# A change to a kernel

A Trainium2 kernel in Tile. Each change is traced through the code before it is run; then its result is given, and at the end why.

## The inputs

From the reference program:

~~~python
kernel_name = 'mk_cond_seq_d4_seqx_r4_7ec04a'
~~~

The reference program's inputs, by name, type and shape:

~~~text
x: float32 [4, 512, 256]
condB_gatescore: float32 [4]
itok_B_0_15: int32 [4]
itok_B_0_7: int32 [4]
itok_B_34_63: int32 [4]
fside_Bx16xSxS_0: float32 [4, 16, 512, 512]
mask_Bx1xSxS_bk0: bool [4, 1, 512, 512]
L0_cond_Wq: float32 [256, 256]
L0_cond_bq: float32 [256]
L0_cond_Wk: float32 [256, 256]
L0_cond_bk: float32 [256]
L0_cond_Wv: float32 [256, 256]
L0_cond_bv: float32 [256]
L0_cond_Wo: float32 [256, 256]
L0_cond_bo: float32 [256]
L0_cond_W1: float32 [256, 1024]
L0_cond_b1: float32 [1024]
L0_cond_W2: float32 [1024, 256]
L0_cond_b2: float32 [256]
L0_cond_gamma1: float32 [256]
L0_cond_beta1: float32 [256]
L0_cond_gamma2: float32 [256]
L0_cond_beta2: float32 [256]
L1_cond_down_W: float32 [64, 256]
L1_cond_down_b: float32 [64]
L1_cond_up_W: float32 [256, 64]
L1_cond_up_b: float32 [256]
L1_cond_expert_W: float32 [16, 64, 64]
L1_cond_expert_b: float32 [16, 64]
L1_cond_domain_emb: float32 [16, 64]
L1_cond_ln_gamma: float32 [256]
L1_cond_ln_beta: float32 [256]
L2_cond_Wi: float32 [8, 256, 1024]
L2_cond_bi: float32 [8, 1024]
L2_cond_Wo: float32 [8, 1024, 256]
L2_cond_bo: float32 [8, 256]
L2_cond_gamma: float32 [8, 256]
L2_cond_beta: float32 [8, 256]
L3_cond_W_ada: float32 [256, 512]
L3_cond_b_ada: float32 [512]
L3_cond_Wq: float32 [256, 256]
L3_cond_bq: float32 [256]
L3_cond_Wk: float32 [256, 256]
L3_cond_bk: float32 [256]
L3_cond_Wv: float32 [256, 256]
L3_cond_bv: float32 [256]
L3_cond_Wo: float32 [256, 256]
L3_cond_bo: float32 [256]
L3_cond_W1: float32 [256, 1024]
L3_cond_b1: float32 [1024]
L3_cond_W2: float32 [1024, 256]
L3_cond_b2: float32 [256]
L3_cond_g2: float32 [256]
L3_cond_beta2: float32 [256]
~~~

## The kernel

This version passes the check below. Parts that the changes do not touch are left out, as marked.

~~~python
import math
from contextlib import ExitStack
import numpy as np
import concourse.bass as bass
import concourse.tile as tile
from concourse import mybir
from concourse.masks import make_identity
from concourse._compat import with_exitstack
F32 = mybir.dt.float32
F32R = mybir.dt.float32r
BF16 = mybir.dt.bfloat16
I32 = mybir.dt.int32
U8 = mybir.dt.uint8
# ... lines 14 to 16 left out
B, T, D, H, DH, FF = 4, 512, 256, 16, 16, 1024
P = 128
NT = T // P
KT = D // P
FC = FF // P
# ... lines 22 to 28 stand in the diff
    nc = tc.nc
    sb = ctx.enter_context(tc.tile_pool(name="sb", bufs=1))
    psp = ctx.enter_context(tc.tile_pool(name="psp", bufs=1, space=bass.MemoryType.PSUM))
    drp = ctx.enter_context(tc.tile_pool(name="drp", bufs=1, space=bass.MemoryType.DRAM))
    cnt = [0]
    MARKS.clear()
    def mark(l):
        MARKS.append((nc.get_next_instruction_name(), l))
    def uid(s):
        cnt[0] += 1
        return f"{s}_{cnt[0]}"
    def st(shape, dt, tag, bufs=1):
        return sb.tile(shape, dt, tag=tag, name=uid(tag), bufs=bufs)
    def pt(shape, tag, bufs):
        return psp.tile(shape, F32, tag=tag, name=uid(tag), bufs=bufs)
    def mm_bank():
        return pt([P, 512], "mm", 2)
    ident = st([P, P], F32, "ident")
# ... lines 47 to 52 stand in the diff
    nc.gpsimd.memset(mhalf, -0.5)
    cmask = st([P, T], BF16, "cmask")
    nc.gpsimd.memset(cmask, 0.0)
    nc.gpsimd.affine_select(
        cmask[:, T - P :], cmask[:, T - P :], [[-1, P]], ALU.is_ge, NEG, base=0, channel_multiplier=1
# ... lines 58 to 62 left out
    def row_bcast(src, n, tag, bufs=1):
# ... lines 64 to 66 left out
    def split(hi, lo, src):
        nc.vector.tensor_copy(hi, src)
        nc.vector.tensor_tensor(lo, src, hi.bitcast(F32), ALU.subtract)
    def dh(ap):
        return ap.rearrange("p (h d) -> p d h", d=DH)
    def mm3(o, l, r, start, stop):
        nc.tensor.matmul(o, l[0], r[0], start=start, stop=False)
        nc.tensor.matmul(o, l[0], r[1], start=False, stop=False)
        nc.tensor.matmul(o, l[1], r[0], start=False, stop=stop)
# ... lines 76 to 82 stand in the diff
            hook(rv)
        if gamma is not None:
            for kk in range(k):
                nc.vector.tensor_scalar(
                    rv[:, kk], rv[:, kk], gamma[:, kk : kk + 1], 1.0 if scale is None else scale, ALU.mult, ALU.mult
                )
        elif scale is not None:
            nc.vector.tensor_scalar(rv, rv, scale, None, ALU.mult)
        hi = st([P, k, n], F32R, tag + "h")
        lo = st([P, k, n], F32R, tag + "l")
# ... lines 93 to 111 left out
        ps = mm_bank()
# ... lines 113 to 117 left out
    def fold_row(rv, k, beta, bias_b, tag):
        ps = mm_bank()
        for kk in range(k):
            nc.tensor.matmul(
                ps[:, :D], beta[:, kk : kk + 1].to_broadcast([P, P]), rv[:, kk, :], start=kk == 0, stop=kk == k - 1
            )
        o = st([P, D], F32, tag)
        nc.vector.tensor_tensor(o, ps[:, :D], bias_b, ALU.add)
        return o
    def spill(b):
        xs = drp.tile([T, D], F32, tag="xs", name=uid("xs"), bufs=4)
# ... lines 129 to 135 stand in the diff
        s6 = st([P, NT, 6], F32, "s6", 2)
        mv = st([P, NT, 2], F32, "mv", 3)
        for i in range(NT):
            nc.vector.bn_stats(s6[:, i], x[:, i])
            nc.vector.bn_aggr(mv[:, i], s6[:, i])
        ve = st([P, NT], F32, "ve", 2)
        nc.vector.tensor_scalar(ve, mv[:, :, 1], eps, None, ALU.add)
# ... lines 143 to 151 stand in the diff
    def ln_affine(h, x, eps, gam, bet):
        mv, rs = ln_stats(x, eps)
# ... lines 154 to 160 stand in the diff
            ps = mm_bank()
            for i in range(NT):
# ... lines 163 to 169 stand in the diff
        nc.gpsimd.memset(v, 0.0)
# ... lines 171 to 177 stand in the diff
            for f in range(KT):
                ps = mm_bank()
                for k in range(KT):
                    mm3(ps, sl(w, slice(None), k, slice(f * P, (f + 1) * P)), sl(hT, slice(None), k), k == 0, k == KT - 1)
                hml = st([P, 3, T], BF16, "qk", 2)
                r1 = st([P, T], F32, "g", 2)
                nc.scalar.activation(hml[:, 0], ps, AF.Identity, bias=bcol[:, f : f + 1])
                nc.vector.scalar_tensor_tensor(r1, ps, bcol[:, f : f + 1], hml[:, 0], ALU.add, ALU.subtract)
# ... lines 186 to 191 stand in the diff
        for i in range(NT):
            ps = mm_bank()
# ... lines 194 to 278 stand in the diff
            if hh % 2 == 1:
# ... lines 280 to 366 stand in the diff
        for x, k in enumerate(k_list):
# ... lines 368 to 378 stand in the diff
                for i in range(2):
                    o = acc[:, i]
                    ts_ = slice(i * P, (i + 1) * P)
                    beg, end = c == 0 and i == 0, c == FC - 1
# ... lines 383 to 425 stand in the diff
            def hook(rv):
                r["b"] = fold_cols(rv, beta, I[f"{pre}_b{c}"], f"A_fb{c}", sc or 1.0, c != "v")
            Wd[c] = load_w(w2d(I[f"{pre}_W{c}"], KT), KT, D, f"A_W{c}", gamma, sc, hook, c != "v")
            Wd["b" + c] = r["b"]
        bvf = r["b"]
        def hooko(rv):
            r["o"] = fold_row(rv, KT, bvf, bo, "A_fbo")
        Wd["o"] = load_w(w2d(I[f"{pre}_Wo"], KT), KT, D, "A_Wo", None, None, hooko)
        Wd["bo"] = r["o"]
# ... lines 435 to 441 stand in the diff
                hook(rv, n)
# ... lines 443 to 451 stand in the diff
                nc.vector.tensor_scalar(r2, r2, scale2, None, ALU.mult)
            w2.append((st([P, FC // 2, D], F32R, "F2h", 2), st([P, FC // 2, D], F32R, "F2l", 2)))
# ... lines 454 to 460 stand in the diff
            for f in range(4):
                for kk in range(KT):
                    nc.tensor.matmul(
                        ps[:, f : f + 1], rv[:, kk, f * P : (f + 1) * P], beta[:, kk : kk + 1],
                        start=kk == 0, stop=kk == KT - 1,
# ... lines 466 to 521 stand in the diff
        for k in range(KT):
            nc.tensor.transpose(ps[:, k * A : (k + 1) * A], dw[:, k * P : (k + 1) * P], ident[:A, :A])
        dwt = st([P, KT, A], F32, "g", 2)
# ... lines 525 to 531 stand in the diff
        for k in range(KT):
            nc.tensor.transpose(ps[:A, k * P : (k + 1) * P], uw[:, k], ident)
        uwt = st([A, D], F32, "g", 2)
        nc.scalar.copy(uwt, ps[:A, :D])
        W1["up"] = (st([A, D], F32R, "uwh"), st([A, D], F32R, "uwl"))
        split(*W1["up"], uwt)
# ... lines 538 to 557 left out
        for b in range(B):
# ... lines 559 to 566 left out
            we = st([A, A], F32, "we", 1)
            nc.vector.tensor_scalar(we, ident[:A, :A], inv[:, b : b + 1], None, ALU.mult)
            nc.vector.scalar_tensor_tensor(we, ps[:A, :A], val[:, b : b + 1], we, ALU.mult, ALU.add)
            pair = (st([A, A], F32R, f"weh{b}"), st([A, A], F32R, f"wel{b}"))
            split(*pair, we)
            bb = st([A, 1], F32, f"ebb{b}")
# ... lines 573 to 582 stand in the diff
        g = st([P, T], F32, "g", 2)
# ... lines 584 to 590 stand in the diff
        gh2 = st([P, T], F32R, "gh", 2)
# ... lines 592 to 614 stand in the diff
            I["L2_cond_Wi"][dsl].rearrange("e (k p) n -> p (e k) n", p=P),
            I["L2_cond_Wo"][dsl].rearrange("e (k p) n -> p (e k) n", p=P),
            None,
        )
        b1 = st([P, FC], F32, "E_b1", 2)
        nc.sync.dma_start(b1, I["L2_cond_bi"][dsl].rearrange("e (n p) -> p (e n)", p=P))
# ... lines 621 to 639 stand in the diff
        ids = st([P, B], I32, "ids3")
        nc.sync.dma_start(ids, I["itok_B_34_63"].partition_broadcast(P))
        tf = st([P, B], F32, "tf")
        nc.vector.tensor_copy(tf, ids)
        q0 = st([P, B], F32, "q0")
        qh = st([P, B], BF16, "q0h")
# ... lines 646 to 657 left out
        nf = st([P, B], F32, "nf")
# ... lines 659 to 662 left out
        for n in range(2):
# ... lines 664 to 674 left out
            nc.vector.tensor_tensor(y, y, nf, ALU.add)
            nc.vector.tensor_scalar(y, y, 3.14159, -3.14159, ALU.min, ALU.max)
            nc.scalar.activation(s[:, n], y, AF.Sin)
        th = st([P, 2, B], F32, "th3")
        nc.scalar.activation(th, s, AF.Tanh, scale=0.5)
        nc.vector.tensor_scalar(th, th, 0.5, 0.5, ALU.mult, ALU.add)
# ... lines 681 to 687 stand in the diff
        nc.sync.dma_start(bb, I["L3_cond_b_ada"].partition_broadcast(P))
        ps = mm_bank()
        for k in range(KT):
            nc.tensor.matmul(ps, W3["emb"][:, k, b : b + 1].to_broadcast([P, P]), wa[:, k], start=k == 0, stop=k == KT - 1)
        ss = st([P, 2, D], F32, "z", 1)
        nc.vector.tensor_tensor(ss.rearrange("p n d -> p (n d)"), ps, bb, ALU.add)
# ... lines 694 to 770 stand in the diff
                               "gamma1", "beta1", "gamma2", "beta2")],
    *[f"L1_cond_{n}" for n in ("down_W", "down_b", "up_W", "up_b", "expert_W", "expert_b", "domain_emb",
                               "ln_gamma", "ln_beta")],
    *[f"L2_cond_{n}" for n in ("Wi", "bi", "Wo", "bo", "gamma", "beta")],
    *[f"L3_cond_{n}" for n in ("W_ada", "b_ada", "Wq", "bq", "Wk", "bk", "Wv", "bv", "Wo", "bo", "W1", "b1",
                               "W2", "b2", "g2", "beta2")],
]
def kernel(**inputs):
# ... lines 779 to 781 left out
    half = D // 2
    arrays = {n: np.ascontiguousarray(inputs[n]) for n in _INS}
    arrays["mask_Bx1xSxS_bk0"] = arrays["mask_Bx1xSxS_bk0"].view(np.int32)
    arrays["freqs"] = np.exp(
        np.arange(half, dtype=np.float32) * np.float32(-math.log(10000.0) / (half - 1))
    ).astype(np.float32)
    I = {}
    feed = {}
    for n, a in arrays.items():
        feed[f"in_{n}_dram"] = a
        I[n] = nc.dram_tensor(f"in_{n}_dram", a.shape, mybir.dt.from_np(a.dtype), kind="ExternalInput").ap()
    out = nc.dram_tensor("out_0_dram", (B, T, D), F32, kind="ExternalOutput").ap()
    with tile.TileContext(nc) as tc:
        kernel_body(tc, I, out)
    r = run_bass_kernel_spmd(nc, [feed], core_ids=[0])
    return r.results[0]["out_0_dram"]
~~~

## The check

Each version is built for the chip and then run in the instruction-level simulator with its race detector on. The run must end, and the outputs must be finite and agree with the reference within bounds. A version can fail by a data race, a semaphore race, a deadlock, NaN or inf, wrong values, a read of memory that it has not written, or a refusal by the build. The simulator fills memory that was never written with NaN and refuses most reads of bytes that still belong to an earlier tile. Tile gives a tile its slot at its first write; tiles of one tag take their slots in the order in which the code first writes them, while other ready work may be reordered; a deadlock over slots is found when the kernel is built.

## Change 1, to the kernel above

~~~diff
--- before.py
+++ after.py
@@ -22,7 +22,8 @@
 A = 64
 NEG = -1.0e30
 LOOK, LAG = 3, 2
-AHEAD = 0
+CLAG = 22
+BURST = 4
 MARKS = []
 @with_exitstack
 def kernel_body(ctx, tc, I, out):
@@ -47,6 +48,8 @@
     make_identity(nc, ident)
     negid = st([P, P], BF16, "negid")
     nc.scalar.mul(negid, ident, NEG)
+    identb = st([P, P], BF16, "identb")
+    nc.vector.tensor_copy(identb, ident)
     one1 = st([1, 1], F32, "one1")
     nc.gpsimd.memset(one1, 1.0)
     mhalf = st([P, NT], F32, "mhalf")
@@ -76,7 +79,7 @@
     def sl(pair, *idx):
         return tuple(t[idx] for t in pair)
     def load_w(src, k, n, tag, gamma=None, scale=None, hook=None, perm=False):
-        raw = st([P, 1024], F32, "wst", 2)
+        raw = st([P, 1024], F32, "wst", 1)
         rv = raw[:, : k * n].rearrange("p (k n) -> p k n", n=n)
         nc.sync.dma_start(rv, src)
         if hook is not None:
@@ -129,7 +132,7 @@
         nc.sync.dma_start(xs.rearrange("(i p) d -> p i d", p=P), X[b])
         X[b] = xs
     def fetch(b):
-        x = st([P, NT, D], F32, "X", 3)
+        x = st([P, NT, D], F32, "X", 2)
         nc.sync.dma_start(x, X[b].rearrange("(i p) d -> p i d", p=P))
         X[b] = x
     def ln_stats(x, eps):
@@ -143,9 +146,10 @@
         rs = st([P, NT], F32, "rs", 3)
         nc.gpsimd.tensor_tensor(rs, ve, mhalf, ALU.pow)
         return mv, rs
-    def ln_plain(x, eps):
+    def ln_plain(x, eps, h=None):
         mv, rs = ln_stats(x, eps)
-        h = st([P, NT, D], F32, "act", 2)
+        if h is None:
+            h = st([P, NT, D], F32, "act", 3)
         for i in range(NT):
             nc.gpsimd.tensor_scalar(h[:, i], x[:, i], mv[:, i, 0:1], rs[:, i : i + 1], ALU.subtract, ALU.mult)
         return h
@@ -154,7 +158,7 @@
         for i in range(NT):
             nc.vector.scalar_tensor_tensor(h[:, i], x[:, i], mv[:, i, 0:1], gam, ALU.subtract, ALU.mult)
             nc.vector.scalar_tensor_tensor(h[:, i], h[:, i], rs[:, i : i + 1], bet, ALU.mult, ALU.add)
-    def trans_split(h):
+    def trans_split(h, r):
         hi = st([P, KT, T], F32R, "hTh", 2)
         lo = st([P, KT, T], F32R, "hTl", 2)
         for k in range(KT):
@@ -163,7 +167,8 @@
                 nc.tensor.transpose(ps[:, i * P : (i + 1) * P], h[:, i, k * P : (k + 1) * P], ident)
             nc.scalar.copy(hi[:, k], ps)
             nc.vector.tensor_tensor(lo[:, k], ps, hi[:, k].bitcast(F32), ALU.subtract)
-        return hi, lo
+            yield 0.43, False
+        r.append((hi, lo))
     vaug = []
     for j in range(2):
         v = st([P, NT, 18, 17], F32, f"vaug{j}")
@@ -171,7 +176,7 @@
         nc.gpsimd.memset(v[:, :, 0:16, 16:17], 1.0)
         vaug.append(v)
     vcount = [0]
-    def qkv(hT, W):
+    def qkv(hT, W, res):
         scr = []
         for n, (w, bcol) in enumerate(((W["q"], W["bq"]), (W["k"], W["bk"]))):
             s = drp.tile([3, D, T], BF16, tag=f"scr{n}", name=uid("scr"), bufs=2)
@@ -186,6 +191,7 @@
                 nc.gpsimd.tensor_scalar(hml[:, 1], r1, 1.0, None, ALU.mult)
                 nc.vector.tensor_tensor(hml[:, 2], r1, hml[:, 1], ALU.subtract)
                 nc.sync.dma_start(s[:, f * P : (f + 1) * P, :].rearrange("c p t -> p c t"), hml)
+                yield 1.28, False
             scr.append(s)
         va = vaug[vcount[0] % 2]
         vcount[0] += 1
@@ -194,85 +200,129 @@
             for k in range(KT):
                 mm3(ps[:, :D], sl(hT, slice(None), k, slice(i * P, (i + 1) * P)), sl(W["v"], slice(None), k), k == 0, k == KT - 1)
             nc.scalar.copy(va[:, i, 0:16, 0:16], ps[:, :D].rearrange("p (h d) -> p h d", d=DH))
-        return scr[0], scr[1], va
+            yield 0.64, False
+        res.append((scr[0], scr[1], va))
     kstk = []
-    for j in range(2):
+    for j in range(3):
         k_ = st([99, 4, T], BF16, f"kst{j}")
         nc.gpsimd.memset(k_[96:99], 1.0)
         kstk.append(k_)
     kcount = [0]
     def load_stack(qs, ks, g):
-        qst = st([99, 4, T], BF16, "qst", 2)
-        kst = kstk[kcount[0] % 2]
+        qst = st([99, 4, T], BF16, "qst", 3)
+        kst = kstk[kcount[0] % 3]
         kcount[0] += 1
         qv, kv = (z.rearrange("c (d h) t -> (c d) h t", h=H)[:, 4 * g : 4 * g + 4] for z in (qs, ks))
+        for r0, n in ((0, 48), (48, 32), (80, 16)):
+            nc.sync.dma_start(kst[r0 : r0 + n], kv[:n])
         for r0, c in ((0, 0), (16, 0), (32, 0), (48, 1), (64, 1), (80, 2)):
             nc.sync.dma_start(qst[r0 : r0 + 16], qv[16 * c : 16 * c + 16])
-        for r0, n in ((0, 48), (48, 32), (80, 16)):
-            nc.sync.dma_start(kst[r0 : r0 + n], kv[:n])
         return qst, kst
-    def normalise(av, g, ctxt):
-        avs = st([P, T], F32, "avs", 1)
-        nc.scalar.copy(avs, av)
-        ps = pt([P, 512], "pt", 2)
-        for i in range(NT):
-            nc.tensor.transpose(ps[:, i * P : (i + 1) * P], avs[:, i * P : (i + 1) * P], ident)
-        pv = ps.rearrange("p (i h e) -> p i h e", i=NT, h=4)
-        rc = st([P, NT, 4, 1], F32, "rc", 2)
-        nc.vector.reciprocal(rc, pv[:, :, :, 16:17])
-        for i in range(NT):
+    class Attention:
+        look = LOOK
+        def __init__(self, b, qkva):
+            self.b = b
+            self.qkva = qkva
+            self.nf = self.nb = 0
+            self.late = []
+            self.stk, self.PT = {}, {}
+            self.av = None
+        def begin(self):
+            self.qs, self.ks, va = self.qkva[self.b]
+            self.vf = va.rearrange("p i h e -> p i (h e)")
+            self.ctxt = st([P, NT, D], F32, "ctx", 1)
+        def ready(self):
+            return self.b in self.qkva
+        def front(self):
+            if self.nf == 0:
+                self.begin()
+            n = self.nf
+            self.nf += 1
+            mark(f"{self.name}.{self.b}")
+            if n % 16 == 0:
+                self.stk[n // 16] = load_stack(self.qs, self.ks, n // 16)
+            self.fill(n // 16, n % 16 // 4, n % 4)
+        def can_front(self, look):
+            return self.nf < 64 and self.nf - self.nb < look and self.ready()
+        def back(self):
+            mark(f"{self.name}.{self.b}")
+            n = self.nb
+            self.nb += 1
+            self.late = [(k - 1, f) for k, f in self.late]
+            for k, f in self.late:
+                if k == 0:
+                    f()
+            self.late = [(k, f) for k, f in self.late if k > 0]
+            if n < 64:
+                self.weigh(n // 16, n % 16 // 4, n % 4)
+            m = n - LAG
+            if 0 <= m < 64 and m % 4 == 3:
+                g, i = m // 16, m % 16 // 4
+                if i == 0:
+                    self.av = pt([P, 512], "av", 1)
+                self.gather(g, i)
+                if i == NT - 1:
+                    avs = st([P, T], F32, "avs", 1)
+                    nc.scalar.copy(avs, self.av)
+                    self.late.append((2, lambda: self.normalise(avs, g)))
+        def done(self):
+            return self.nb >= 64 + LAG and not self.late
+        def normalise(self, avs, g):
+            ps = pt([P, 512], "pt", 2)
+            for i in range(NT):
+                nc.tensor.transpose(ps[:, i * P : (i + 1) * P], avs[:, i * P : (i + 1) * P], ident)
+            pv = ps.rearrange("p (i h e) -> p i h e", i=NT, h=4)
+            rc = st([P, NT, 4, 1], F32, "rc", 2)
+            nc.vector.reciprocal(rc, pv[:, :, :, 16:17])
             nc.vector.tensor_tensor(
-                ctxt[:, i, 64 * g : 64 * g + 64].rearrange("p (h d) -> p h d", d=DH),
-                pv[:, i, :, 0:16],
-                rc[:, i].to_broadcast([P, 4, DH]),
+                self.ctxt[:, :, 64 * g : 64 * g + 64].rearrange("p i (h d) -> p i h d", d=DH),
+                pv[:, :, :, 0:16],
+                rc.to_broadcast([P, NT, 4, DH]),
                 ALU.mult,
             )
-    def causal_attention(qkva):
-        qs, ks, va = qkva
-        vflat = va.rearrange("p i h e -> p i (h e)")
-        ctxt = st([P, NT, D], F32, "ctx", 1)
-        stk, mxs, PTs, av = {}, {}, {}, {}
-        def peak(g, n):
-            i, hh = n // 4, n % 4
-            if n == 0:
-                stk[g] = load_stack(qs, ks, g)
-                mxs[g] = st([P, NT, 4], F32, "mx4", 2)
-            qst, kst = stk[g]
+    class Causal(Attention):
+        name = "att0"
+        look = CLAG
+        def fill(self, g, i, hh):
+            if (i, hh) == (0, 0):
+                self.mx = st([P, NT, 4], F32, "mx4", 2)
+            qst, kst = self.stk[g]
             w = (i + 1) * P
             ps = pt([P, 512], "s", 2)
             nc.tensor.matmul(ps[:, :w], qst[:96, hh, i * P : w], kst[:96, hh, :w], start=True, stop=True)
             nc.vector.tensor_tensor_reduce(
                 ps[:, :w], ps[:, :w], cmask[:, T - w :], -1.0, 3.0e38, ALU.add, ALU.min,
-                accum_out=mxs[g][:, i, hh : hh + 1],
+                accum_out=self.mx[:, i, hh : hh + 1],
             )
-            if n == 15:
-                mx = mxs.pop(g)
-                b16 = st([P, 2, NT, 4], BF16, "mb", 2)
-                m3 = st([P, NT, 3, 4], F32, "m3", 2)
+            if (i, hh) == (NT - 1, 3):
+                m3 = st([P, NT, 4, 3], BF16, "m3", 2)
                 r = st([P, NT, 4], F32, "mr", 2)
-                nc.vector.tensor_copy(b16[:, 0], mx)
-                nc.vector.tensor_copy(m3[:, :, 0], b16[:, 0])
-                nc.vector.tensor_tensor(r, mx, b16[:, 0], ALU.subtract)
-                nc.vector.tensor_copy(b16[:, 1], r)
-                nc.vector.tensor_copy(m3[:, :, 1], b16[:, 1])
-                nc.vector.tensor_tensor(m3[:, :, 2], r, b16[:, 1], ALU.subtract)
-                ps = pt([P, 512], "s", 2)
-                for j in range(NT):
-                    nc.tensor.transpose(
-                        ps[:12, j * P : (j + 1) * P], m3[:, j].rearrange("p y h -> p (y h)"), ident
-                    )
-                mr = st([12, T], BF16, "mrow", 1)
-                nc.scalar.copy(mr, ps[:12])
-                sc = drp.tile([12, T], BF16, tag="mscr", name=uid("mscr"), bufs=2)
-                nc.sync.dma_start(sc, mr)
-                nc.sync.dma_start(qst[96:99], sc.rearrange("(y h) t -> y h t", y=3))
-        def weigh(g, n):
-            c, hh = n // 4, n % 4
-            qst, kst = stk[g]
+                nc.vector.tensor_copy(m3[:, :, :, 0], self.mx)
+                nc.vector.tensor_tensor(r, self.mx, m3[:, :, :, 0], ALU.subtract)
+                nc.vector.tensor_copy(m3[:, :, :, 1], r)
+                nc.vector.tensor_tensor(m3[:, :, :, 2], r, m3[:, :, :, 1], ALU.subtract)
+                self.m3 = m3
+        def peaks(self, g, hh):
+            ps = pt([P, 512], "pt", 2)
+            for i in range(NT):
+                nc.tensor.matmul(
+                    ps[96:99, i * P : (i + 1) * P], self.m3[:, i, hh], identb, start=True, stop=True,
+                    tile_position=(0, 96),
+                )
+            nc.scalar.copy(self.stk[g][0][96:99, hh], ps[96:99])
+        def front(self):
+            super().front()
+            n = self.nf - 1
+            if n >= 16 and 2 <= n % 16 < 6:
+                self.peaks(n // 16 - 1, n % 16 - 2)
+            if n == 63:
+                self.late += [(k + 2, lambda k=k: self.peaks(3, k)) for k in range(4)]
+        def weigh(self, g, c, hh):
+            qst, kst = self.stk[g]
             w = T - c * P
             if hh % 2 == 0:
-                PTs[(g, c, hh // 2)] = st([P, 2, T], F32, "PT", 3)
-            PT = PTs[(g, c, hh // 2)]
+                self.PT[(g, c, hh // 2)] = st([P, 2, T], F32, "PT", 3)
+            PT = self.PT[(g, c, hh // 2)]
             ps = pt([P, 512], "pt", 2)
             nc.tensor.matmul(ps[:, :w], kst[:, hh, c * P : (c + 1) * P], qst[:, hh, c * P :], start=True, stop=True)
             nc.scalar.activation(PT[:, hh % 2, :w], ps[:, :w], AF.Exp)
@@ -280,87 +330,71 @@
                 nc.gpsimd.affine_select(
                     PT[:, :, :P], PT[:, :, :P], [[0, 2], [1, P]], ALU.is_ge, 0.0, base=0, channel_multiplier=-1
                 )
-        def gather(g, c):
-            if c == 0:
-                av[g] = pt([P, 512], "av", 1)
+        def gather(self, g, c):
             for hh in range(4):
                 h = 4 * g + hh
                 nc.tensor.matmul(
-                    av[g][32 * hh : 32 * hh + 32, c * P :],
-                    vflat[:, c, 17 * h : 17 * h + 32],
-                    PTs[(g, c, hh // 2)][:, hh % 2, : T - c * P],
+                    self.av[32 * hh : 32 * hh + 32, c * P :],
+                    self.vf[:, c, 17 * h : 17 * h + 32],
+                    self.PT[(g, c, hh // 2)][:, hh % 2, : T - c * P],
                     start=c == 0, stop=c == NT - 1, tile_position=(0, 32 * hh), skip_group_check=True,
                 )
-            if c == NT - 1:
-                normalise(av[g], g, ctxt)
-        for n in range(16 * 5 + AHEAD + 2):
-            if n < 64:
-                peak(n // 16, n % 16)
-            m = n - 16 - AHEAD
-            if 0 <= m < 64:
-                weigh(m // 16, m % 16)
-            m -= 2
-            if 0 <= m < 64 and m % 4 == 3:
-                gather(m // 16, m % 16 // 4)
-        return ctxt
-    def attention(qkva, bias, mask):
-        qs, ks, va = qkva
-        vflat = va.rearrange("p i h e -> p i (h e)")
-        ctxt = st([P, NT, D], F32, "ctx", 1)
-        stk, avs_, scs, PTs = {}, {}, {}, {}
-        def first(t):
-            g, i, hh = t
-            if (i, hh) == (0, 0):
-                stk[g] = load_stack(qs, ks, g)
-            if hh % 2 == 0:
-                sc2 = st([P, 2, T], F32, "stage", 5)
-                h0 = 4 * g + hh
-                nc.sync.dma_start(sc2, bias[h0 : h0 + 2, i * P : (i + 1) * P, :].rearrange("h q k -> q h k"))
-                scs[t] = sc2[:, 0]
-                scs[(g, i, hh + 1)] = sc2[:, 1]
-            sc = scs[t]
-            qst, kst = stk[g]
+    class Biased(Attention):
+        name = "att3"
+        def begin(self):
+            super().begin()
+            b = self.b
+            m8 = st([P, NT, T // 4], I32, "qk", 2)
+            nc.sync.dma_start(m8, I["mask_Bx1xSxS_bk0"][b, 0].rearrange("(i p) k -> p i k", p=P))
+            self.mk = st([P, NT, T], BF16, "mk", 1)
+            nc.vector.tensor_copy(
+                self.mk.rearrange("p i k -> p (i k)"), m8.rearrange("p i k -> p (i k)").bitcast(U8)
+            )
+            self.sc = {}
+            self.nload = 0
+        def load(self):
+            n = self.nload
+            self.nload += 2
+            if n >= 64:
+                return
+            g, i, hh = n // 16, n % 16 // 4, n % 4
+            t = st([P, 2, T], F32, "stage", 5)
+            h0 = 4 * g + hh
+            nc.sync.dma_start(
+                t, I["fside_Bx16xSxS_0"][self.b, h0 : h0 + 2, i * P : (i + 1) * P, :].rearrange("h q k -> q h k")
+            )
+            self.sc[n], self.sc[n + 1] = t[:, 0], t[:, 1]
+        def fill(self, g, i, hh):
+            n = 16 * g + 4 * i + hh
+            while self.nload <= n:
+                self.load()
+            qst, kst = self.stk[g]
+            sc = self.sc[n]
             ps = pt([P, 512], "s", 2)
-            nc.tensor.matmul(ps, negid, mask[:, i], start=True, stop=False)
+            nc.tensor.matmul(ps, negid, self.mk[:, i], start=True, stop=False)
             nc.tensor.matmul(ps, qst[:96, hh, i * P : (i + 1) * P], kst[:96, hh], start=False, stop=True)
             mx = st([P, 1], F32, "mx", 5)
             nc.vector.tensor_tensor_reduce(sc, ps, sc, -1.0, 3.0e38, ALU.add, ALU.min, accum_out=mx)
             nc.gpsimd.tensor_scalar(sc, sc, -1.0, mx, ALU.mult, ALU.add)
-        def second(t):
-            g, i, hh = t
-            sc = scs.pop(t)
+        def weigh(self, g, i, hh):
+            sc = self.sc.pop(16 * g + 4 * i + hh)
             if hh % 2 == 0:
-                PTs[(g, i, hh // 2)] = st([P, 2, T], F32, "PT", 3)
-            PT = PTs[(g, i, hh // 2)]
+                self.PT[(g, i, hh // 2)] = st([P, 2, T], F32, "PT", 3)
+            PT = self.PT[(g, i, hh // 2)]
             pp = pt([P, 512], "pt", 2)
             for c in range(NT):
                 nc.tensor.transpose(pp[:, c * P : (c + 1) * P], sc[:, c * P : (c + 1) * P], ident)
             nc.scalar.activation(PT[:, hh % 2], pp, AF.Exp)
-        def third(g, i):
-            if i == 0:
-                avs_[g] = pt([P, 512], "av", 1)
-            av = avs_[g]
+        def gather(self, g, i):
             for c in range(NT):
                 for hh in range(4):
                     h = 4 * g + hh
                     nc.tensor.matmul(
-                        av[32 * hh : 32 * hh + 32, i * P : (i + 1) * P],
-                        vflat[:, c, 17 * h : 17 * h + 32],
-                        PTs[(g, i, hh // 2)][:, hh % 2, c * P : (c + 1) * P],
+                        self.av[32 * hh : 32 * hh + 32, i * P : (i + 1) * P],
+                        self.vf[:, c, 17 * h : 17 * h + 32],
+                        self.PT[(g, i, hh // 2)][:, hh % 2, c * P : (c + 1) * P],
                         start=c == 0, stop=c == NT - 1, tile_position=(0, 32 * hh),
                     )
-            if i == NT - 1:
-                normalise(av, g, ctxt)
-        todo = [(g, i, hh) for g in range(4) for i in range(NT) for hh in range(4)]
-        for n in range(len(todo) + LOOK + LAG):
-            if n < len(todo):
-                first(todo[n])
-            if 0 <= n - LOOK < len(todo):
-                second(todo[n - LOOK])
-            m = n - LOOK - LAG
-            if 0 <= m < len(todo) and m % 4 == 3:
-                third(*todo[m][:2])
-        return ctxt
     def proj_tok(lT, w, i, k_list):
         ps = mm_bank()
         n = len(k_list)
@@ -368,11 +402,28 @@
             mm3(ps[:, :D], sl(lT, slice(None), k, slice(i * P, (i + 1) * P)), sl(w, slice(None), k), x == 0, x == n - 1)
         return ps[:, :D]
     def ffn(hT, w1, w2, b1, kind, finish):
-        pend = []
-        def second(half, cc, gh, gl):
-            if cc == 0:
-                accs[half] = pt([P, 2, D], "acc", 1)
-            acc = accs[half]
+        def up(half, cc):
+            tk = slice(half * 256, half * 256 + 256)
+            ps = mm_bank().rearrange("p (u t) -> p u t", u=2)
+            for u in range(2):
+                c = 2 * cc + u
+                cs = slice((c % 4) * P, (c % 4 + 1) * P)
+                for k in range(KT):
+                    mm3(ps[:, u], sl(w1[c // 4], slice(None), k, cs), sl(hT, slice(None), k, tk), k == 0, k == KT - 1)
+            g = st([P, 2, 256], F32, "g", 2)
+            gh = st([P, 2, 256], F32R, "gh", 2)
+            gl = st([P, 2, 256], F32R, "gl", 2)
+            for u in range(2):
+                c = 2 * cc + u
+                if kind == "gelu":
+                    nc.scalar.activation(g[:, u], ps[:, u], AF.Gelu, bias=b1[:, c : c + 1])
+                else:
+                    nc.scalar.activation(g[:, u], ps[:, u], AF.Sigmoid, bias=b1[1][:, c : c + 1], scale=1.702)
+                    nc.vector.scalar_tensor_tensor(g[:, u], ps[:, u], b1[0][:, c : c + 1], g[:, u], ALU.add, ALU.mult)
+            nc.scalar.copy(gh, g)
+            nc.vector.tensor_tensor(gl, g, gh.bitcast(F32), ALU.subtract)
+            return gh, gl
+        def down(acc, cc, gh, gl):
             for u in range(2):
                 c = 2 * cc + u
                 wh, wl = w2[c // 4][0][:, c % 4], w2[c // 4][1][:, c % 4]
@@ -383,43 +434,25 @@
                     nc.tensor.matmul(o, gh[:, u, ts_], wh, start=beg, stop=False, skip_group_check=True)
                     nc.tensor.matmul(o, gh[:, u, ts_], wl, start=False, stop=False, skip_group_check=True)
                     nc.tensor.matmul(o, gl[:, u, ts_], wh, start=False, stop=end, skip_group_check=True)
-            if cc == FC // 2 - 1:
-                for i in range(2):
-                    finish(2 * half + i, acc[:, i])
-        accs = {}
         for half in range(2):
-            tk = slice(half * 256, half * 256 + 256)
+            acc = None
+            last = None
             for cc in range(FC // 2):
-                ps = mm_bank().rearrange("p (u t) -> p u t", u=2)
-                for u in range(2):
-                    c = 2 * cc + u
-                    cs = slice((c % 4) * P, (c % 4 + 1) * P)
-                    for k in range(KT):
-                        mm3(ps[:, u], sl(w1[c // 4], slice(None), k, cs), sl(hT, slice(None), k, tk), k == 0, k == KT - 1)
-                g = st([P, 2, 256], F32, "g", 2)
-                gh = st([P, 2, 256], F32R, "gh", 2)
-                gl = st([P, 2, 256], F32R, "gl", 2)
-                if kind == "gelu":
-                    for u in range(2):
-                        nc.scalar.activation(g[:, u], ps[:, u], AF.Gelu, bias=b1[:, 2 * cc + u : 2 * cc + u + 1])
+                new = up(half, cc)
+                yield 1.28, True
+                if acc is None:
+                    acc = pt([P, 2, D], "acc", 1)
                 else:
-                    z = st([P, 2, 256], F32, "z", 1)
-                    for u in range(2):
-                        c = 2 * cc + u
-                        nc.scalar.activation(g[:, u], ps[:, u], AF.Tanh, bias=b1[1][:, c : c + 1], scale=0.851)
-                        nc.scalar.activation(z[:, u], ps[:, u], AF.Identity, bias=b1[0][:, c : c + 1])
-                    nc.gpsimd.tensor_scalar(g, g, 1.0, 1.0, ALU.mult, ALU.add)
-                    nc.vector.tensor_tensor(g, z, g, ALU.mult)
-                nc.scalar.copy(gh, g)
-                nc.vector.tensor_tensor(gl, g, gh.bitcast(F32), ALU.subtract)
-                pend.append((half, cc, gh, gl))
-                if len(pend) > 1:
-                    second(*pend.pop(0))
-        second(*pend.pop(0))
+                    down(acc, cc - 1, *last)
+                    yield 1.28, cc < FC // 2 - 1
+                last = new
+            down(acc, FC // 2 - 1, *last)
+            for i in range(2):
+                finish(2 * half + i, acc[:, i])
+            yield 1.28, False
     w2d = lambda a, k: a.rearrange("(k p) n -> p k n", p=P)
     W0 = {}
     def prep_attn(pre, Wd, gamma, beta):
-        mark("prep")
         bo = row_bcast(I[f"{pre}_bo"], D, "z")
         r = {}
         for c, sc in (("q", 0.25), ("k", None), ("v", None)):
@@ -435,7 +468,7 @@
     def load_ffn(src1, src2, gamma, hook=None, scale2=None):
         w1, w2 = [], []
         for n in range(2):
-            raw = st([P, 1024], F32, "wst", 2)
+            raw = st([P, 1024], F32, "wst", 1)
             rv = raw.rearrange("p (k n) -> p k n", n=FF // 2)
             nc.sync.dma_start(rv, src1[:, :, n * 512 : n * 512 + 512])
             if hook is not None:
@@ -443,9 +476,9 @@
             if gamma is not None:
                 for k in range(KT):
                     nc.vector.tensor_scalar(rv[:, k], rv[:, k], gamma[:, k : k + 1], None, ALU.mult)
-            w1.append((st([P, KT, FF // 2], F32R, "F1h", 3), st([P, KT, FF // 2], F32R, "F1l", 3)))
+            w1.append((st([P, KT, FF // 2], F32R, "F1h", 2), st([P, KT, FF // 2], F32R, "F1l", 2)))
             split(*w1[-1], rv)
-            raw = st([P, 1024], F32, "wst", 2)
+            raw = st([P, 1024], F32, "wst", 1)
             r2 = raw.rearrange("p (k n) -> p k n", n=D)
             nc.sync.dma_start(r2, src2[:, 4 * n : 4 * n + 4])
             if scale2 is not None:
@@ -454,7 +487,6 @@
             split(*w2[-1], r2)
         return w1, w2
     def prep_ffn(pre, Wd, gamma, beta, sig):
-        mark("prep")
         b1 = col_load(I[f"{pre}_b1"], FC, "F_b1")
         def hook(rv, n):
             ps = mm_bank()
@@ -466,56 +498,53 @@
                     )
             nc.vector.tensor_tensor(b1[:, 4 * n : 4 * n + 4], ps[:, :4], b1[:, 4 * n : 4 * n + 4], ALU.add)
         Wd["w1"], Wd["w2"] = load_ffn(
-            w2d(I[f"{pre}_W1"], KT), w2d(I[f"{pre}_W2"], FC), gamma, hook, 0.5 if sig else None
+            w2d(I[f"{pre}_W1"], KT), w2d(I[f"{pre}_W2"], FC), gamma, hook
         )
         if sig:
             b17 = st([P, FC], F32, "F_b17")
-            nc.vector.tensor_scalar(b17, b1, 0.851, None, ALU.mult)
+            nc.vector.tensor_scalar(b17, b1, 1.702, None, ALU.mult)
             Wd["b1"] = (b1, b17)
         else:
             Wd["b1"] = b1
         Wd["b2"] = row_bcast(I[f"{pre}_b2"], D, "F_b2")
-    X, XA, Q, C = {}, {}, {}, {}
+    X, XA, Q0, Q3 = {}, {}, {}, {}
     gate = row_bcast(I["condB_gatescore"], B, "gate")
     def l0_pre(b):
-        mark(f"l0pre.{b}")
-        x = st([P, NT, D], F32, "act", 2)
+        x = st([P, NT, D], F32, "act", 3)
         nc.sync.dma_start(x, I["x"][b].rearrange("(i p) d -> p i d", p=P))
-        h = ln_plain(x, 1e-5)
-        hT = trans_split(h)
-        Q[b] = qkv(hT, W0)
-    def l0_att(b):
-        mark(f"l0att.{b}")
-        C[b] = causal_attention(Q[b])
+        ln_plain(x, 1e-5, x)
+        r = []
+        yield from trans_split(x, r)
+        yield from qkv(r[0], W0, r)
+        Q0[b] = r[1]
     def l0_post(b):
-        mark(f"wo.{b}")
-        c = C[b]
-        x = st([P, NT, D], F32, "X", 3)
+        x = st([P, NT, D], F32, "X", 2)
         nc.sync.dma_start(x, I["x"][b].rearrange("(i p) d -> p i d", p=P))
         X[b] = x
-        cT = trans_split(c)
-        x1 = st([P, NT, D], F32, "act", 2)
-        for i in range(NT):
-            ps = proj_tok(cT, W0["o"], i, range(KT))
-            nc.vector.tensor_tensor(x1[:, i], ps, W0["bo"], ALU.add)
-            nc.gpsimd.tensor_tensor(x1[:, i], x[:, i], x1[:, i], ALU.add)
+        r = []
+        yield from trans_split(att0[b].ctxt, r)
+        x1 = st([P, NT, D], F32, "act", 3)
+        for i in range(NT):
+            nc.gpsimd.tensor_tensor(x1[:, i], x[:, i], W0["bo"], ALU.add)
+            ps = proj_tok(r[0], W0["o"], i, range(KT))
+            nc.vector.tensor_tensor(x1[:, i], ps, x1[:, i], ALU.add)
+            yield 0.64, False
         XA[b] = x1
     def l0_ffn(b):
-        mark(f"l0_ffn.{b}")
         x, x1 = X[b], XA[b]
-        hT = trans_split(ln_plain(x1, 1e-5))
+        r = []
+        yield from trans_split(ln_plain(x1, 1e-5), r)
         for i in range(NT):
             nc.gpsimd.tensor_tensor(x1[:, i], x1[:, i], x[:, i], ALU.subtract)
             nc.gpsimd.tensor_tensor(x1[:, i], x1[:, i], W0["b2"], ALU.add)
         def finish(i, acc):
             nc.vector.tensor_tensor(x1[:, i], acc, x1[:, i], ALU.add)
             nc.vector.scalar_tensor_tensor(x[:, i], x1[:, i], gate[:, b : b + 1], x[:, i], ALU.mult, ALU.add)
-        ffn(hT, W0["w1"], W0["w2"], W0["b1"], "gelu", finish)
+        yield from ffn(r[0], W0["w1"], W0["w2"], W0["b1"], "gelu", finish)
         spill(b)
     W1 = {}
     def prep_l1():
-        mark("prep")
-        raw = st([P, 1024], F32, "wst", 2)
+        raw = st([P, 1024], F32, "wst", 1)
         dw = raw[:A, :D]
         nc.sync.dma_start(dw, I["L1_cond_down_W"])
         ps = mm_bank()
@@ -525,7 +554,7 @@
         nc.scalar.copy(dwt, ps[:, : KT * A].rearrange("p (k a) -> p k a", a=A))
         W1["down"] = (st([P, KT, A], F32R, "dwh"), st([P, KT, A], F32R, "dwl"))
         split(*W1["down"], dwt)
-        raw = st([P, 1024], F32, "wst", 2)
+        raw = st([P, 1024], F32, "wst", 1)
         uw = raw[:, : KT * A].rearrange("p (k a) -> p k a", a=A)
         nc.sync.dma_start(uw, I["L1_cond_up_W"].rearrange("(k p) a -> p k a", p=P))
         ps = mm_bank()
@@ -573,10 +602,11 @@
             nc.vector.scalar_tensor_tensor(bb, eb[:, 0:1], val[:, b : b + 1], eb[:, 1:2], ALU.mult, ALU.add)
             W1["ex"].append((pair, bb))
     def l1(b):
-        mark(f"l1.{b}")
         fetch(b)
         x = X[b]
-        xT = trans_split(x)
+        r = []
+        yield from trans_split(x, r)
+        xT = r[0]
         ps = mm_bank()
         for k in range(KT):
             mm3(ps[:A], sl(W1["down"], slice(None), k), sl(xT, slice(None), k), k == 0, k == KT - 1)
@@ -584,7 +614,9 @@
         nc.scalar.activation(g[:A], ps[:A], AF.Gelu, bias=W1["db"])
         gh = st([P, T], F32R, "gh", 2)
         gl = st([P, T], F32R, "gl", 2)
-        split(gh[:A], gl[:A], g[:A])
+        nc.scalar.copy(gh[:A], g[:A])
+        nc.vector.tensor_tensor(gl[:A], g[:A], gh[:A].bitcast(F32), ALU.subtract)
+        yield 1.28, False
         pair, bb = W1["ex"][b]
         ps = mm_bank()
         mm3(ps[:A], pair, (gh[:A], gl[:A]), True, True)
@@ -592,23 +624,25 @@
         gl2 = st([P, T], F32R, "gl", 2)
         nc.scalar.activation(gh2[:A], ps[:A], AF.Identity, bias=bb)
         nc.vector.scalar_tensor_tensor(gl2[:A], ps[:A], bb, gh2[:A].bitcast(F32), ALU.add, ALU.subtract)
-        xr = st([P, NT, D], F32, "act", 2)
+        xr = st([P, NT, D], F32, "act", 3)
         for i in range(NT):
             nc.gpsimd.tensor_tensor(xr[:, i], x[:, i], W1["ub"], ALU.add)
+        yield 0.64, False
+        for i in range(NT):
             ps = mm_bank()
             ts_ = slice(i * P, (i + 1) * P)
             mm3(ps[:, :D], (gh2[:A, ts_], gl2[:A, ts_]), W1["up"], True, True)
             nc.vector.tensor_tensor(xr[:, i], ps[:, :D], xr[:, i], ALU.add)
+            yield 0.32, False
         ln_affine(x, xr, 1e-5, W1["g"], W1["be"])
+        spill(b)
     W2 = {}
     def prep_l2_idx():
         ids = st([1, B], I32, "ids2")
         nc.sync.dma_start(ids, I["itok_B_0_7"].rearrange("(o b) -> o b", o=1))
         nc.vector.tensor_scalar(ids, ids, 0, 7, ALU.max, ALU.min)
         W2["ids"] = ids
-    def l2(b):
-        mark(f"l2.{b}")
-        x = X[b]
+    def l2_weights(b):
         rv = nc.sync.value_load(W2["ids"][0:1, b : b + 1], min_val=0, max_val=7)
         dsl = bass.ds(rv, 1)
         w1, w2 = load_ffn(
@@ -621,19 +655,24 @@
         rows = st([P, 3, D], F32, "E_rows", 1)
         for n, nm in enumerate(("bo", "gamma", "beta")):
             nc.sync.dma_start(rows[:, n], I[f"L2_cond_{nm}"][dsl].rearrange("e d -> (e d)").partition_broadcast(P))
-        xT = trans_split(x)
-        xr = st([P, NT, D], F32, "act", 2)
+        W2[b] = w1, w2, b1, rows
+    def l2(b):
+        w1, w2, b1, rows = W2[b]
+        fetch(b)
+        x = X[b]
+        r = []
+        yield from trans_split(x, r)
+        xr = st([P, NT, D], F32, "act", 3)
         for i in range(NT):
             nc.gpsimd.tensor_tensor(xr[:, i], x[:, i], rows[:, 0], ALU.add)
         def finish(i, acc):
             nc.vector.tensor_tensor(xr[:, i], acc, xr[:, i], ALU.add)
-        ffn(xT, w1, w2, b1, "gelu", finish)
+        yield from ffn(r[0], w1, w2, b1, "gelu", finish)
         ln_affine(x, xr, 1e-12, rows[:, 1], rows[:, 2])
     W3 = {}
     half = D // 2
     freqs = np.exp(np.arange(half, dtype=np.float32) * np.float32(-math.log(10000.0) / (half - 1))).astype(np.float32)
     def prep_ada():
-        mark("prep")
         fr = st([P, 1], F32, "fr")
         io = st([P, 1], F32, "io")
         nc.sync.dma_start(fr, I["freqs"].rearrange("(p o) -> p o", o=1))
@@ -681,7 +720,7 @@
         nc.vector.tensor_tensor(s, s, th, ALU.mult)
         W3["emb"] = s
     def ada(b):
-        raw = st([P, 1024], F32, "wst", 2)
+        raw = st([P, 1024], F32, "wst", 1)
         wa = raw[:, : KT * 2 * D].rearrange("p (k n) -> p k n", n=2 * D)
         nc.sync.dma_start(wa, w2d(I["L3_cond_W_ada"], KT))
         bb = st([P, 2 * D], F32, "g", 2)
@@ -694,77 +733,128 @@
         nc.vector.tensor_scalar(ss[:, 0], ss[:, 0], 1.0, None, ALU.add)
         return ss
     def l3_pre(b):
-        mark(f"l3pre.{b}")
         ss = ada(b)
         x = X[b]
         ln_affine(x, x, 1e-5, ss[:, 0], ss[:, 1])
-        hT = trans_split(x)
-        Q[b] = qkv(hT, W3)
-    def l3_att(b):
-        mark(f"l3att.{b}")
-        m8 = st([P, NT, T // 4], I32, "qk", 2)
-        nc.sync.dma_start(m8, I["mask_Bx1xSxS_bk0"][b, 0].rearrange("(i p) k -> p i k", p=P))
-        mk = st([P, NT, T], BF16, "mk", 1)
-        nc.vector.tensor_copy(mk.rearrange("p i k -> p (i k)"), m8.rearrange("p i k -> p (i k)").bitcast(U8))
-        C[b] = attention(Q[b], I["fside_Bx16xSxS_0"][b], mk)
+        r = []
+        yield from trans_split(x, r)
+        yield from qkv(r[0], W3, r)
+        spill(b)
+        Q3[b] = r[1]
     def l3_post(b):
-        mark(f"wo.{b}")
-        x, c = X[b], C[b]
-        cT = trans_split(c)
+        fetch(b)
+        x = X[b]
+        r = []
+        yield from trans_split(att3[b].ctxt, r)
         for i in range(NT):
             nc.gpsimd.tensor_tensor(x[:, i], x[:, i], W3["bo"], ALU.add)
-            ps = proj_tok(cT, W3["o"], i, range(KT))
+            ps = proj_tok(r[0], W3["o"], i, range(KT))
             nc.vector.tensor_tensor(x[:, i], ps, x[:, i], ALU.add)
+            yield 0.64, False
         spill(b)
     def l3_ffn(b):
-        mark(f"l3_ffn.{b}")
         fetch(b)
         x = X[b]
-        hT = trans_split(ln_plain(x, 1e-5))
+        r = []
+        yield from trans_split(ln_plain(x, 1e-5), r)
         for i in range(NT):
             nc.gpsimd.tensor_tensor(x[:, i], x[:, i], W3["b2"], ALU.add)
         def finish(i, acc):
             nc.vector.tensor_tensor(x[:, i], acc, x[:, i], ALU.add)
             nc.sync.dma_start(out[b, i * P : (i + 1) * P, :], x[:, i])
-        ffn(hT, W3["w1"], W3["w2"], W3["b1"], "sig", finish)
+        yield from ffn(r[0], W3["w1"], W3["w2"], W3["b1"], "sig", finish)
+    def call(f, *a):
+        f(*a)
+        return
+        yield
+    def chain(*gens):
+        for label, g in gens:
+            mark(label)
+            for y in g:
+                yield y
+                mark(label)
+    def mix(a, b):
+        live = [a, b]
+        while live:
+            for g in list(live):
+                while True:
+                    try:
+                        y = next(g)
+                    except StopIteration:
+                        live.remove(g)
+                        break
+                    yield y
+                    if not y[1]:
+                        break
+    def run(att, nxt, dense, total):
+        spent = 0.0
+        def ahead(extra=0):
+            if att is None:
+                if nxt is not None and nxt.can_front(nxt.look + extra):
+                    nxt.front()
+            elif att.can_front(att.look + extra):
+                att.front()
+            elif att.nf >= 64 and nxt is not None:
+                held = 4 - att.nb // 16 + (nxt.nf + 15) // 16
+                left = 64 - att.nb if nxt.look > 8 else 0
+                if (nxt.nf % 16 or held < 3) and nxt.can_front(nxt.look + extra - left):
+                    nxt.front()
+        def step():
+            nonlocal dense, spent
+            while dense is not None:
+                try:
+                    cost, more = next(dense)
+                except StopIteration:
+                    dense = None
+                    return
+                spent += cost
+                ahead(more and BURST)
+                if not more:
+                    return
+        while att is not None and not att.done():
+            ahead()
+            if att.nb < 64 and att.nf - att.nb < min(att.look, 64 - att.nb):
+                continue
+            att.back()
+            while dense is not None and spent < total * att.nb / 64:
+                step()
+        while dense is not None:
+            step()
     cols = {k: col_load(I[k], KT, k) for k in (
         "L0_cond_gamma1", "L0_cond_beta1", "L0_cond_gamma2", "L0_cond_beta2", "L3_cond_g2", "L3_cond_beta2")}
+    att0 = [Causal(b, Q0) for b in range(B)]
+    att3 = [Biased(b, Q3) for b in range(B)]
+    ring = tc.manual_schedule(engines={mybir.EngineType.PE, mybir.EngineType.Activation})
+    ring.__enter__()
     prep_attn("L0_cond", W0, cols["L0_cond_gamma1"], cols["L0_cond_beta1"])
-    l0_pre(0)
-    l0_att(0)
-    l0_pre(1)
-    prep_ffn("L0_cond", W0, cols["L0_cond_gamma2"], cols["L0_cond_beta2"], False)
-    prep_ada()
-    prep_l1()
-    prep_l2_idx()
-    l0_att(1)
-    l0_post(0)
-    l0_ffn(0)
-    l0_pre(2)
-    l0_att(2)
-    l0_post(1)
-    l0_ffn(1)
-    l0_pre(3)
-    l0_att(3)
-    l0_post(2)
-    l0_ffn(2)
-    l0_post(3)
-    prep_attn("L3_cond", W3, None, None)
-    l0_ffn(3)
-    l1(0)
-    l2(0)
-    l3_pre(0)
-    for b in range(B):
-        l3_att(b)
-        if b < B - 1:
-            l1(b + 1)
-            l2(b + 1)
-            l3_pre(b + 1)
-        else:
-            prep_ffn("L3_cond", W3, cols["L3_cond_g2"], cols["L3_cond_beta2"], True)
-        l3_post(b)
-    for b in range(B):
-        l3_ffn(b)
+    run(None, None, chain(("pre0.0", l0_pre(0))), 0)
+    def rest():
+        prep_ffn("L0_cond", W0, cols["L0_cond_gamma2"], cols["L0_cond_beta2"], False)
+        yield 1.0, False
+        prep_ada()
+        prep_l1()
+        prep_l2_idx()
+        yield 1.0, False
+    run(att0[0], att0[1], chain(("pre0.1", l0_pre(1)), ("prep", rest())), 12)
+    for b in range(1, 3):
+        run(att0[b], att0[b + 1], chain(
+            (f"pre0.{b + 1}", l0_pre(b + 1)), (f"post0.{b - 1}", l0_post(b - 1)), (f"ffn0.{b - 1}", l0_ffn(b - 1))), 33)
+    run(att0[3], None, chain(("post0.2", l0_post(2)), ("ffn0.2", l0_ffn(2)),
+                             ("prep", call(prep_attn, "L3_cond", W3, None, None))), 25)
+    run(None, None, mix(chain(("post0.3", l0_post(3)), ("ffn0.3", l0_ffn(3)), ("prep", call(l2_weights, 0))),
+                        chain(("l1.0", l1(0)), ("l1.1", l1(1)))), 0)
+    run(None, att3[0], mix(chain(("l2.0", l2(0)), ("pre3.0", l3_pre(0)), ("prep", call(l2_weights, 1))),
+                           chain(("l1.2", l1(2)), ("l1.3", l1(3)))), 0)
+    run(att3[0], att3[1], chain(("l2.1", l2(1)), ("prep", call(l2_weights, 2)), ("pre3.1", l3_pre(1))), 31)
+    run(att3[1], att3[2], chain(("l2.2", l2(2)), ("prep", call(l2_weights, 3)), ("pre3.2", l3_pre(2)),
+                                ("post3.0", l3_post(0))), 34)
+    run(att3[2], att3[3], chain(
+        ("l2.3", l2(3)), ("prep", call(prep_ffn, "L3_cond", W3, cols["L3_cond_g2"], cols["L3_cond_beta2"], True)),
+        ("pre3.3", l3_pre(3)), ("post3.1", l3_post(1))), 34)
+    run(att3[3], None, chain(("post3.2", l3_post(2)), ("ffn3.0", l3_ffn(0)), ("ffn3.1", l3_ffn(1)),
+                             ("ffn3.2", l3_ffn(2))), 66)
+    run(None, None, chain(("post3.3", l3_post(3)), ("ffn3.3", l3_ffn(3))), 0)
+    ring.__exit__(None, None, None)
 _INS = [
     "x", "condB_gatescore", "itok_B_0_15", "itok_B_0_7", "itok_B_34_63", "fside_Bx16xSxS_0", "mask_Bx1xSxS_bk0",
     *[f"L0_cond_{n}" for n in ("Wq", "bq", "Wk", "bk", "Wv", "bv", "Wo", "bo", "W1", "b1", "W2", "b2",
~~~

### Trace

1. Hunks in order.
   - Constants: `CLAG = 22`, `BURST = 4`. New `identb` (256 bytes per partition). `wst` goes 2→1, `X` 3→2, `act` 2→3.
   - `trans_split`, `qkv` and `ffn` become generators with yielded costs. `kst` and `qst` go 2→3.
   - The attention loops become the `Attention`, `Causal` and `Biased` classes. The peak rows of `qst` now come from a bf16 matmul into PSUM partitions 96:99, not through DRAM.
   - `ffn` is split into `up` and `down`, with Sigmoid in place of Tanh. `F1h`/`F1l` go 3→2. `l1` now spills, and `l2` and `l3_post` fetch.
   - The driver `run`/`mix`/`chain` sits under `tc.manual_schedule(engines={PE, Activation})`.

2. Space. Added: `identb` 256, one `kst` 4096, one `qst` 4096, one `act` 4096. Removed, besides small tiles such as `mb`: `wst` 4096, `X` 4096, `F1h` and `F1l` 8192, `mrow` 1024. The net is a shrink. PSUM holds mm 2, s 2, pt 2, av 1, acc 1, which is 8 banks.

3. Is `peaks` legal? `m3[:, i, hh]` is [128, 3] bf16 and `identb` is [128, 128] bf16, so the output is [3, 128] at partition 96. `tile_position=(0, 96)` agrees with that start partition, as the Trainium skill's TensorE page asks. ScalarE copies PSUM 96:99 to `qst` 96:99. The residues `r - m3[..,1]` are the same three bf16 parts as before, and `mx` is the negated maximum.

4. Are the peak rows written before `weigh` reads them? The first `back` needs `nf - nb >= 22`, so fronts 0..21 have run. `peaks(0, 0..3)` runs at n = 18..21. Group 1 is weighed from nb = 16, when nf = 38, and its peaks came at 34..37. Group 3: front 63 is reached at nb = 42 or earlier. Its late entries 2..5 fire at backs 43..46, before back 48. `self.m3` is next overwritten at n = 31, 47 and 63, after its four uses.

5. FFN weights. `down(acc, cc - 1, *last)` runs at cc = 1, 2, 3, then `down(acc, 3, *last)`: four in all. Sigmoid with `scale=1.702` and bias `1.702*b1`, times `(ps + b1)`, equals the former 0.5·(1+tanh(0.851·)) form once the 0.5 on W2 is gone.

6. Do `gh` slots jam in `mix`? With `l1` holding one slot, `up(1)` leaves its ScalarE copy waiting for gh(0). The PE instructions `down(0)` follow without needing gh(1), so the slot comes free. `act` peaks at x1, h and xr, which is 3. `hTh` peaks at one per chain, which is 2. `X` likewise has one per chain. These fit.

7. `ctx` has one slot: `self.ctxt = st([P, NT, D], F32, "ctx", 1)`. The successor's first write is the VectorE product in its first `normalise`. The predecessor's last read is the set of PE transposes in `trans_split(att0[b].ctxt, r)` or `att3[b].ctxt`. Which is emitted first?
   - `normalise` for g = 0: m = 15 at back 17, appended with 2, so it runs in back 19. For g = 1 it runs in back 35.
   - Layer 0, `run(att0[1], att0[2], ..., 33)`: `pre0.2` costs 2·0.43 + 4·1.28 + 4·0.64 = 8.54. The post transposes for k = 0 go out once 33·nb/64 > 8.54, at nb = 17 (8.77). Those for k = 1 go out at nb = 18 (9.28 > 8.97). Both precede back 19, so this run holds by one step.
   - `att0[3]` takes `post0.2` first in its chain, which holds.

8. The same count for layer 3, `run(att3[1], att3[2], chain(l2.2, prep, pre3.2, post3.0), 34)`. `l2.2` costs 0.86 + 2·8·1.28 = 21.34 and `pre3.2` costs 8.54, together 29.88. `post3.0` begins only when 34·nb/64 > 29.88, so at nb = 57. The new `ctx` is written from back 19. The old one, `att3[0].ctxt`, is read only by `l3_post(0)`, from nb = 57.

9. What follows for the machine?
   - At back 19 the PE transposes `avs` into a `pt` tile and `reciprocal` reads it. The `tensor_tensor` into `self.ctxt` then waits for the `ctx` slot, so that `pt` slot stays taken.
   - Weighs 19..34 can go on through the other `pt` slot.
   - At back 35 the second `normalise` transposes into the second `pt` slot, and its product waits on the same `ctx` tile. Both `pt` slots are now held.
   - The `weigh` in back 35 then needs a `pt` tile for `nc.tensor.transpose(pp...)`. PE cannot issue it.
   - The transposes that would free `ctx` stand behind it in PE's written order, some 22 backs later.

10. Could the scheduler lift the transposes of `post3.0` forward? PE and Activation are named in `manual_schedule`, entered by `ring.__enter__()` before all this work. By its name and argument it keeps those two engines in written order, though its body is not printed. Without it, PE work that is ready could move ahead and open the cycle. With it, the cycle is closed: ctx → post3.0 transposes → PE order → `pt` → normalise product → ctx. `run(att3[2], ...)` has `post3.1` last too and repeats it.

11. Remaining places. `stage` with 5 slots: `Q3[1]` becomes ready only at nb = 62, so few pairs are live at that hand-over. `xs`: each batch is fetched before it is spilled again. `kst` with three buffers is guarded by `held < 3`. No fault is found in these.

12. Weighing. The values and the new matmul look sound. The one fault is the single `ctx` slot against a late `post3.0` under a fixed PE order. It does not depend on timing, and a build that assigns slots would meet it. The forecast is a deadlock over slots found at build. The doubt left is what `manual_schedule` enforces.

Verdict before the run: it deadlocks (chance of passing: 12 in 100).

### Result

The version deadlocked.

~~~text
DeadlockException: Deadlock detected!
Tile X_2259_10798 (needed by I-10799, InstDMACopy from kernel.py::136) is waiting for a slot of tag 'X' of pool 'sb' (bufs=2); all of that tag's slots are held by X_1881_8877, X_2210_10534.
Tile ctx_1861_8783 (needed by I-9411, InstTensorTensor from kernel.py::277) is waiting for a slot of tag 'ctx' of pool 'sb' (bufs=1); all of that tag's slots are held by ctx_1499_6970.
Tile F2h_2106_10039 (needed by I-10041, InstTensorCopy from kernel.py::71) is waiting for a slot of tag 'F2h' of pool 'sb' (bufs=2); all of that tag's slots are held by F2h_1754_8259, F2h_2100_10027.
Tile E_rows_2109_10045 (needed by I-10046, InstDMACopy from kernel.py::657) is waiting for a slot of tag 'E_rows' of pool 'sb' (bufs=1); all of that tag's slots are held by E_rows_1757_8265.
Tile wst_2110_10050 (needed by I-10051, InstDMACopy from kernel.py::725) is waiting for a slot of tag 'wst' of pool 'sb' (bufs=1); all of that tag's slots are held by wst_2105_10037.
Tile stage_2129_10146 (needed by I-10147, InstDMACopy from kernel.py::363) is waiting for a slot of tag 'stage' of pool 'sb' (bufs=5); all of that tag's slots are held by stage_2051_9788, stage_2060_9837, stage_2070_9876, stage_2079_9939, stage_2087_9970.
Tile pt_2069_9869 (needed by I-9870, InstMatmult from kernel.py::386) is waiting for a slot of tag 'pt' of pool 'psp' (bufs=2); all of that tag's slots are held by pt_1981_9404, pt_2067_9861.
If the tiles on a line above must be live at the same time, raise bufs= for their tag or give some of them another tag.
  line 884, in kernel: with tile.TileContext(nc) as tc:
~~~

## Trying a fix

Steps 7 to 10 of the trace found it: `ctx_1861_8783` is the new context, `ctx_1499_6970` is `att3[0].ctxt`, I-9411 is the first product in `normalise`, and `pt_2069_9869` is the starved PE tile. Two contexts must live together, so `ctx` needs two slots.

~~~diff
--- before.py
+++ after.py
@@ -231,5 +231,5 @@
             self.qs, self.ks, va = self.qkva[self.b]
             self.vf = va.rearrange("p i h e -> p i (h e)")
-            self.ctxt = st([P, NT, D], F32, "ctx", 1)
+            self.ctxt = st([P, NT, D], F32, "ctx", 2)
         def ready(self):
             return self.b in self.qkva
~~~

With two slots `att3[1]` writes while `att3[0]` waits for `post3.0`; that read is emitted before `att3[2]` writes, and `post3.1` likewise precedes `att3[3]`. The slot adds 4096 bytes per partition, within the 4864 bytes that step 2's figures leave. At later hand-overs at most four `stage` pairs are live of five. The other lines look like consequences; a race or wrong values past the build remain the main risk. Chance of passing: 85 in 100.

The patched version passed the check.

The run bears out the forecast: the build no longer stops, so the later `ctx` hand-overs find a slot, and the simulated outputs pass the check; the patched version was not run on a chip. The second slot cures the fault and adds no order. It gives up 4096 bytes per partition. Alternatively, `post3.0` and `post3.1` could head their chains, as `post3.2` does; no run tested that.

## Why change 1 failed

The rule, from the message and the check's slot statement: a tile waits at its first write until a slot of its tag is free, so that slot's last reader must not stand, in a fixed engine order, behind work that needs the waiting write or a slot which the waiting instruction keeps taken, here a `pt` slot, which `weigh` needs.

Before the change, `l3_post(b)` stood before `l3_att(b + 1)`, so one slot served layer 3. Layer 0 had `l0_att(1)` before `l0_post(0)`, but no `manual_schedule` is printed there.

On a chip. The build stops while the instructions are being ordered, so no program exists and nothing reaches a chip.

The trace in hindsight. Steps 7 to 10 decided it, and they hold on a recount: layer 0 emits its transposes at nb = 17 and 18, before back 19, while layer 3 emits them from nb = 57. Step 10 rested on the unprinted body of `manual_schedule`; the deadlock supports its reading that PE keeps written order. Step 10's expectation that the next run repeats the fault was not reached, since the build stopped first. The patched version keeps PE in `engines` and passes, so the fixed order does no harm once `ctx` has two slots. Its pass also supports steps 3 and 5, on the peak matmul and the Sigmoid form, which the stopped build had left open.

To carry over. When a change interleaves stages under a fixed engine order, count for each tag where the last reader of the tile that must give up its slot is emitted against the new tile's first write. Then check which other slots the waiting instruction holds.
